# A change to a kernel

A Trainium2 kernel in raw Bass. Each change is traced through the code before it is run; then its result is given, and at the end why.

## The inputs

From the reference program:

~~~python
kernel_name = 'mk_prb_d1_jaxref_r8_83dc16'
~~~

The reference program's inputs, by name, type and shape:

~~~text
L0_attn_hidden_states: float32 [4, 1024, 256]
L0_attn_w_q: float32 [256, 256]
L0_attn_w_k: float32 [256, 256]
L0_attn_w_v: float32 [256, 256]
L0_attn_w_o: float32 [256, 256]
L0_attn_eg_w1: float32 [64, 256]
L0_attn_eg_b1: float32 [64]
L0_attn_eg_w2: float32 [1, 64]
L0_attn_eg_b2: float32 [1]
L0_attn_memory_gate: float32 [16]
L0_attn_fine_memories: float32 [4, 16, 16, 16]
L0_attn_fine_memory_norms: float32 [4, 16, 16]
L0_ffn_gate_weight: float32 [8, 256]
L0_ffn_w_gate: float32 [8, 176, 256]
L0_ffn_w_up: float32 [8, 176, 256]
L0_ffn_w_down: float32 [8, 256, 176]
L0_ffn_sw_gate: float32 [352, 256]
L0_ffn_sw_up: float32 [352, 256]
L0_ffn_sw_down: float32 [256, 352]
~~~

## The kernel

This version passes the check below. Parts that the changes do not touch are left out, as marked.

~~~python
import numpy as np
import concourse.bass as bass
from concourse import mybir
from contextlib import ExitStack
F32 = mybir.dt.float32
F32R = mybir.dt.float32r
BF16 = mybir.dt.bfloat16
I32 = mybir.dt.int32
ALU = mybir.AluOpType
ACT = mybir.ActivationFunctionType
AX = mybir.AxisListType
P = 128
B, SEQ, H = 4, 1024, 256
T = B * SEQ
NTA = T // P
NT = SEQ // P
NS = 2
ST = SEQ // NS
TS = ST // P
KC = H // P
NH, HD, NM = 16, 16, 4
HH = NH // KC
HE = HD + 1
E, F, FS = 8, 176, 352
TOP = 2
FC = F // 2
G1 = H // 4
EPS = 1e-6
LN_EPS = 1e-5
NP = NH // 2
PP = NP // KC
MV = NM * (HD + 1) + HE
WN = 2 * HD + 2 * (NM + 1)
SF = (P, P, FS - 2 * P)
SF_ORDER = (2, 0, 1)
NBLK = TOP * T // P + E - 1
UNROLL = 4
SLOTS = -(-(NBLK + 1) // UNROLL) * UNROLL
NI = SLOTS + 8
WUP = KC * E * 2 * F
WQKV = KC * 3 * H
W_PIECE, Q_PIECE = WUP // B, WQKV // B
D_PIECE = E * 2 * H // B
def places(nc, scope):
    def sb(name, shape, dt=F32):
        return scope.enter_context(nc.sbuf_tensor(name, shape, dt))
    def bank(name):
        return scope.enter_context(nc.psum_tensor(name, [P, 512], F32))
    def sem(name):
        return scope.enter_context(nc.semaphore(name))
    return sb, bank, sem
def three(pe, out, a, b, start, stop):
    pe.matmul(out, a[0], b[0], start=start, stop=False)
    pe.matmul(out, a[0], b[1], start=False, stop=False)
    return pe.matmul(out, a[1], b[0], start=False, stop=stop)
def chain(eng, done, before=0):
    links = [0]
    def link(ins):
        links[0] += 1
        ins.then_inc(done, 1)
        eng.wait_ge(done, before + links[0])
    return link, links
TOKEN_LINKS = 15
def tokens_phase(nc, d, c, w):
    with ExitStack() as scope:
        sb, bank, sem = places(nc, scope)
# ... lines 67 to 98 left out
        def carve(buffer, n, m=None):
            size = n * (m or 1)
            part = old[buffer][:, taken[buffer]:taken[buffer] + size]
            taken[buffer] += size
            return part if m is None else part.rearrange("p (n m) -> p n m", m=m)
# ... lines 104 to 133 left out
        POOL_LINKS = 3
        NB = NS * len(SF)
# ... lines 136 to 158 left out
            def tokens(u, index):
                sp.dma_start(x_in[u][:, :, :], x_tok[bass.ds(index, 1), :, :, :]
                             .rearrange("b p t c -> p (b t) c")).then_inc(s_x[u], 16)
# ... lines 162 to 197 left out
        def _(pe):
# ... lines 199 to 202 left out
            with pe.Fori(0, B // 2) as it:
                for u in range(2):
                    b = it * 2 + (2 + u)
                    for s in range(NS):
                        pe.wait_ge(s_xn, b * NT + (s + 1) * TS)
                        for kc in range(KC):
# ... lines 209 to 216 left out
                            mm.then_inc(s_xT, 1)
                    def hidden(k):
                        s, f = k // len(SF), SF_ORDER[k % len(SF)]
                        sup = slice(s * ST, (s + 1) * ST)
# ... lines 221 to 238 left out
                    def logits(s):
                        pe.wait_ge(s_silu, b * NB + s * len(SF) + 1)
                        pe.wait_ge(s_xl, b * NS * KC + KC + s + 1)
                        if s:
                            pe.wait_ge(s_lg, b * NS + s)
                        for j in range(TS):
                            mm = pe.matmul(ps_a[s][:, j * E:(j + 1) * E],
                                           logitT[SF[2]:SF[2] + E, j * P:(j + 1) * P],
                                           c["ident"][SF[2]:SF[2] + E, SF[2]:SF[2] + E],
                                           start=True, stop=True)
                        mm.then_inc(s_lgT, 1)
                    def down(s):
                        pe.wait_ge(s_hl, b * NB + (s + 1) * len(SF))
                        for j in range(TS):
                            if j % 2 == 0:
                                pe.wait_ge(s_base, b * 2 * NS + 2 * s + j // 2 - 1)
                            for f in range(len(SF)):
                                mm = three(pe, ps_y[j // 2][:, (j % 2) * H:(j % 2 + 1) * H],
                                           [hT[i][0:SF[f], f, j * P:(j + 1) * P] for i in range(2)],
                                           [sd[i][0:SF[f], f, :] for i in range(2)],
                                           f == 0, f == len(SF) - 1)
                            if j % 2:
                                mm.then_inc(s_y, 1)
# ... lines 262 to 289 left out
            def normed(b, u, stored):
                act.wait_ge(s_rstd, b + 1)
                act.wait_ge(s_xst[u], stored)
                for t in range(NT):
                    act.activation(xn[u][:, t, :], x_in[u][:, t, :], ACT.Identity,
                                   bias=shift[:, t:t + 1], scale=rstd[:, t:t + 1]).then_inc(s_xn, 1)
# ... lines 296 to 305 left out
                    def silu_of(k):
                        s, f = k // len(SF), SF_ORDER[k % len(SF)]
                        act.wait_ge(s_g, b * NB + k + 1)
                        act.wait_ge(s_gu, b * NB + k - 1)
                        ins = act.activation(silu[0:SF[f], k % 2, :], ps_g[k % 2][0:SF[f], :], ACT.Silu)
                        if f == 2:
                            act.wait_ge(s_lgT, b * NS + s)
                            ins = act.activation(logitT[SF[2]:SF[2] + E, :],
                                                 ps_g[k % 2][SF[2]:SF[2] + E, :], ACT.Copy)
                        ins.then_inc(s_silu, 1)
                    def high(k):
                        s, f = k // len(SF), SF_ORDER[k % len(SF)]
                        act.wait_ge(s_gu, b * NB + k + 1)
                        act.wait_ge(s_y, b * 2 * NS + 2 * s)
                        act.activation(hT[0][0:SF[f], f, :], hf[0:SF[f], k % 2, :], ACT.Copy).then_inc(s_hh, 1)
                    def logits_out(s):
                        act.wait_ge(s_lgT, b * NS + s + 1)
                        act.wait_ge(s_slot, b)
                        act.activation(logit[:, s * TS:(s + 1) * TS, :],
                                       ps_a[s][:, 0:TS * E].rearrange("p (t e) -> p t e", e=E),
                                       ACT.Copy).then_inc(s_lg, 1)
# ... lines 327 to 356 left out
            def norm_stats(b, u, loaded):
                dve.wait_ge(s_x[u], loaded)
                dve.wait_ge(s_xn, b * NT)
                for t in range(NT):
                    ins = dve.bn_stats(stats[:, t, :], x_in[u][:, t, :])
                ins.then_inc(s_st, 1)
                dve.wait_ge(s_st, b + 1)
                dve.memset(tick[:, :], 0.0)
                for t in range(NT):
                    ins = dve.bn_aggr(meanvar[:, t, :], stats[:, t, :])
                ins.then_inc(s_mv, 1)
            norm_stats(2, 0, 32)
            dve.wait_ge(c["s_load"], c["n_load"] * 16)
            dve.tensor_copy(before_bf[:, :], c["before"][:, :]).then_inc(s_pro, 1)
# ... lines 371 to 383 left out
                    def rows_of(k):
                        f = SF_ORDER[k % len(SF)]
                        dve.wait_ge(s_silu, b * NB + k + 1)
                        dve.wait_ge(s_u, b * NB + k + 1)
                        dve.wait_ge(s_hl, b * NB + k - 1)
                        dve.tensor_tensor(hf[0:SF[f], k % 2, :], ps_u[k % 2][0:SF[f], :],
                                          silu[0:SF[f], k % 2, :], ALU.mult).then_inc(s_gu, 1)
                    def low(k):
                        f = SF_ORDER[k % len(SF)]
                        dve.wait_ge(s_hh, b * NB + k + 1)
                        dve.tensor_tensor(hT[1][0:SF[f], f, :], hf[0:SF[f], k % 2, :],
                                          hT[0][0:SF[f], f, :].bitcast(F32), ALU.subtract).then_inc(s_hl, 1)
                    def residual(s):
                        for j in range(2):
                            dve.wait_ge(s_y, b * 2 * NS + 2 * s + j + 1)
                            dve.wait_ge(s_bst[s], b * 16)
                            t = s * TS + 2 * j
                            dve.tensor_tensor(base_sb[:, s, 2 * j:2 * j + 2, :],
                                              ps_y[j][:, :].rearrange("p (t n) -> p t n", n=H),
                                              x_in[u][:, t:t + 2, :], ALU.add).then_inc(s_base, 1)
# ... lines 404 to 419 left out
                    def over_experts(x):
                        return x.unsqueeze(2).broadcast_to([P, NT, E])
# ... lines 422 to 468 left out
            def per_block(x):
                return x.unsqueeze(1).broadcast_to([P, NI, E])
# ... lines 471 to 525 left out
            def scale_and_shift(b):
                link, links = chain(pool, s_pool, b * POOL_LINKS)
                pool.wait_ge(s_mv, b + 1)
                link(pool.tensor_tensor(varp[:, :], meanvar[:, :, 1], ln_eps[:, :], ALU.add))
                link(pool.tensor_tensor(rstd[:, :], varp[:, :], half_neg[:, :], ALU.pow))
                link(pool.tensor_tensor(shift[:, :], meanvar[:, :, 0], neg[:, :], ALU.mult))
                pool.tensor_tensor(shift[:, :], shift[:, :], rstd[:, :], ALU.mult).then_inc(s_rstd, 1)
# ... lines 533 to 548 left out
TABLE_LINKS = 0
def experts_phase(nc, d, c, w):
    with ExitStack() as scope:
        sb, bank, sem = places(nc, scope)
# ... lines 553 to 578 left out
        def _(sp):
            def numbers(j, buf):
                at = sp.value_load(c["start"][0:1, j], min_val=0, max_val=E * T - P)
                sp.dma_start(g_i[buf][:, :], d["lists"][bass.ds(at, P), :]).then_inc(s_gi[buf], 16)
# ... lines 583 to 587 left out
            with sp.Fori(0, SLOTS // UNROLL) as it:
                for u in range(UNROLL):
                    n = it * UNROLL + (u + 4)
                    q = u % 2
                    sp.wait_ge(s_ga[(u + 2) % UNROLL], it * 16 + (16 if u < 2 else 32))
                    numbers(bass.ds(n + 2, 1), (u + 2) % UNROLL)
                    sp.wait_ge(s_y, n - 1)
# ... lines 595 to 599 left out
            for q in range(2):
                sp.wait_ge(s_yst[q], 16 + 8 * SLOTS + (16 if q == 0 else 0))
            for i in range(UNROLL):
                sp.wait_ge(s_gi[i], 16 * (SLOTS // UNROLL + 1 + (i < 2)))
        @block.tensor
        def _(pe):
            def transposed(j_buf, q):
                for kc in range(KC):
                    mm = pe.transpose(ps_x[q][:, kc * P:(kc + 1) * P], xg[j_buf][:, kc * P:(kc + 1) * P],
                                      c["ident"][:, :])
                mm.then_inc(s_xT, 1)
# ... lines 611 to 614 left out
            def down(at_dn, n, q):
                pe.wait_ge(s_hl, n - 1)
                pe.wait_ge(s_y, n - 3)
                for f in range(2):
                    cols = bass.ds(at_dn + f * H, H)
                    mm = three(pe, ps_y[q][:, 0:H], [hb[q][i][:, f, :] for i in range(2)],
                               [w["wd"][i][:, cols] for i in range(2)], f == 0, f == 1)
                mm.then_inc(s_dn, 1)
            with pe.Fori(0, SLOTS // UNROLL) as it:
                word = pe.value_load(c["pack"][0:1, bass.ds(it, 1)], min_val=0, max_val=E ** (UNROLL + 2) - 1)
                def columns(j):
                    expert = word // E ** (j + 2) % E
                    return expert * (2 * F), expert * (2 * H)
                at = [columns(-2), columns(-1), columns(0)]
                for u in range(UNROLL):
# ... lines 630 to 639 left out
                    if u < UNROLL - 1:
                        at.append(columns(u + 1))
                    pe.wait_ge(s_ga[(u + 2) % UNROLL], it * 16 + (16 if u < 2 else 32))
                    transposed((u + 2) % UNROLL, q)
                    down(at_dn, n, q)
# ... lines 645 to 654 left out
            def high_tokens(q):
                act.activation(xb[q][0][:, :, :], ps_x[q][:, 0:H].rearrange("p (k n) -> p k n", k=KC),
                               ACT.Copy).then_inc(s_xh, 1)
# ... lines 658 to 686 left out
            def result(n, q, stored):
                dve.wait_ge(s_dn, n - 1)
                dve.wait_ge(s_yst[q], stored)
                dve.tensor_copy(y_sb[q][:, :], ps_y[q][:, 0:H]).then_inc(s_y, 1)
# ... lines 691 to 707 left out
        def _(pool):
# ... lines 709 to 712 left out
            def fetch(buf, seen, loaded):
                pool.wait_ge(s_gi[buf], loaded)
                pool.wait_ge(s_tick, seen - 1)
                pool.tensor_tensor(tick_e[:, :], c["lane"][:, :], c["lane"][:, :],
                                   ALU.add).then_inc(s_tick, 1)
                pool.indirect_dma_start(xg[buf][:, :], None, d["xn"],
                                        bass.IndirectOffsetOnAxis(ap=g_i[buf][:, :], axis=0)
                                        ).then_inc(s_ga[buf], 16)
# ... lines 721 to 724 left out
            with pool.Fori(0, SLOTS // UNROLL) as it:
                for u in range(UNROLL):
                    n = it * UNROLL + (u + 4)
                    pool.wait_ge(s_xT, n + 2)
                    fetch((u + 1) % UNROLL, n + 6, it * 16 + (32 if u < UNROLL - 1 else 48))
            for i in range(UNROLL):
                pool.wait_ge(s_ga[i], 16 * (SLOTS // UNROLL + 1 + (i < 1)))
def attention_order():
    fill = {t: [] for t in range(NT)}
    fill[0] = [("k", 0, 1, 0), ("split", 0, 1, 0), ("v", 0, 4, 0)]
    fill[1] = [("k", 0, 1, 1), None, ("v", 0, 5, 0)]
    fill[2] = [("split", 0, 1, 1), None, ("v", 0, 6, 0)]
    fill[3] = [None, None, ("v", 0, 7, 0)]
    fill[4] = [("xT", 1, 0, 0), ("xT", 1, 0, 1), ("q", 1, 0, 0), ("q", 1, 0, 1)]
    fill[5] = [("k", 1, 0, 0), ("split", 1, 0, 0), ("k", 1, 0, 1)]
    fill[6] = [("split", 1, 0, 1), ("v", 1, 0, 0), ("v", 1, 1, 0)]
    fill[7] = [("v", 1, 2, 0), ("v", 1, 3, 0)]
    order = [("norms", 0, 0, 0)]
    for t in range(NT):
        more = fill[t] + [None] * 4
        order += [("scores", 0, t, 0), ("scores", 0, t, 1)]
        if t:
            order.append(("fine", 0, t - 1, 0))
        else:
            order.append(("mean", 0, 0, 0))
        order += [("coarseT", 0, t, 0), ("scores", 0, t, 2), ("scores", 0, t, 3)]
        if t:
            order.append(("fine", 0, t - 1, 1))
        order += [("hidden", 0, t, 0), more[0], ("keys", 0, t, 0)]
        if t > 1:
            order.append(("oproj", 0, t - 2, 0))
        if t < NT - 1:
            order.append(("norms", 0, t + 1, 0))
        if t == 0:
            order.append(("weights", 0, 0, 0))
        order += [more[1], ("local", 0, t, 0), more[2], ("gate", 0, t, 0)]
        if t < NT - 1:
            order.append(("state", 0, t, 0))
        order.append(more[3])
        if t:
            order.append(("outT", 0, t - 1, 0))
    last = NT - 1
    order += [("xT", 1, 1, 0), ("fine", 0, last, 0), ("xT", 1, 1, 1), ("fine", 0, last, 1),
              ("oproj", 0, last - 1, 0), ("q", 1, 1, 0), ("q", 1, 1, 1), ("outT", 0, last, 0),
              ("oproj", 0, last, 0)]
    return [x for x in order if x]
ATT_ORDER = attention_order()
NR = 8
RING = [x for x in ATT_ORDER if x[0] not in ("weights", "split")]
TURN = {use: n for n, use in enumerate(RING)}
def attention_phase(nc, d, c, w):
    with ExitStack() as scope:
        sb, bank_, sem = places(nc, scope)
        x_in = sb("xn_in", [P, NT, H])
        xT = [sb(f"a_xT{i}", [P, KC, ST], F32R) for i in range(2)]
        sqT, skT = sb("sqT", [P, KC, SEQ]), sb("skT", [P, KC, SEQ])
        v1 = sb("v1", [P, NT, NH, HE])
        keep, gate = sb("keep", [P, NH]), sb("gate_s", [P, NH])
        half_b2 = sb("half_b2", [P, 1])
        ones = sb("ones", [P, P])
        q_st = sb("q_st", [P, NP, SEQ], F32R)
        k_st = sb("k_st", [P, NP, SEQ], F32R)
        parts = {what: [sb(f"{what}_part{i}", [P, KC, ST], F32R) for i in range(2)] for what in ("q", "k")}
        mem = sb("mem_all", [P, NP, MV])
        mem_part = [sb(f"mem_part{i}", [P, NP, MV], F32R) for i in range(2)]
        fine_st = sb("fine_st", [P, NP, NM, 2, HD], F32R)
        coarse_st = sb("coarse_st", [P, NP, WN], F32R)
        norm_bd = sb("norm_bd", [P, KC, PP, NM, 2])
        alive = sb("alive", [P, NM + 1])
        nsum = sb("nsum", [P, NM + 1])
        elu_e, elu_r = sb("elu_e", [P, 2, ST]), sb("elu_r", [P, 2, ST])
        qsum, qtot, qmean = sb("qsum", [P, KC, NS]), sb("qtot", [P, KC]), sb("qmean", [P, KC, P])
        mw, mw_m = sb("mw", [P, NP, NM, 2]), sb("mw_m", [P, 2, NP, 2])
        probs = sb("probs", [P, 4, 4, P])
        k_tok = sb("k_tok", [P, H])
        state, kvm = sb("state", [P, KC, HH * HE]), sb("kvm", [P, KC, HH * HE])
        den = sb("den", [P, NH])
        rn_of = [sb(f"rn{q}", [P, NP, NM + 1, 2]) for q in range(2)]
        local, coarseT = sb("local", [P, H]), sb("coarseT", [P, KC, P])
        coarse_of = [sb(f"coarse{q}", [P, H]) for q in range(2)]
        hid, e_t = sb("hid", [G1, P]), sb("e_t", [P, 3])
        coef, coef_c = sb("coef", [P, NP, NM, 2]), sb("coef_c", [P, NH])
        rest = sb("rest", [P, H])
        prod, part = sb("prod", [P, NP, NM, 2 * HD]), sb("part", [P, NP, 2, 2 * HD])
        att = sb("att", [P, H])
        attT = [sb(f"attT{q}", [P, KC, P]) for q in range(2)]
        from_b, cw_b = sb("from_b", [P, TOP, NT], I32), sb("cw_b", [P, TOP, NT])
        yg = [sb(f"yg{i}", [P, TOP, H]) for i in range(4)]
        tick_a = sb("tick_a", [P, 1])
        total = sb("total", [P, NT, H])
        low_rows = probs[:, :, :, :].rearrange("p a b c -> p (a b c)")[:, 0:NP * MV]
        ring = [bank_(f"a_ring{i}") for i in range(NR)]
        s_gexp, s_nsum, s_pro, s_ones, s_pdve = (
            sem("a_gexp"), sem("a_nsum"), sem("a_pro"), sem("a_ones"), sem("a_pdve"))
        s_dve, s_pool = sem("a_dve"), sem("a_pool")
        s_tick, s_qtot = sem("a_tick"), sem("a_qtot")
        s_ga = [sem(f"a_ga{i}") for i in range(4)]
        s_x, s_bx, s_out, s_fb, s_yc, s_ysum, s_sum = (
            sem("a_x"), sem("a_bx"), sem("a_out"), sem("a_fb"), sem("a_yc"), sem("a_ysum"),
            sem("a_sum"))
        ready = {name: sem(f"a_ps_{name}") for name in
                 ("xT", "q", "v", "mean", "k", "norms", "keys", "scores", "outT", "coarseT",
                  "hidden", "local", "gate", "state", "fine", "oproj")}
        s_xh, s_xl, s_v = sem("a_xh"), sem("a_xl"), sem("a_v")
        s_elu, s_elu_used, s_sq, s_sk = sem("a_elu"), sem("a_elu_used"), sem("a_sq"), sem("a_sk")
        s_ph, s_pl, s_st = ({what: sem(f"a_{n}_{what}") for what in ("q", "k")} for n in ("ph", "pl", "st"))
        s_mem, s_mh, s_zero = sem("a_mem"), sem("a_mh"), sem("a_zero")
        s_qmean, s_mean, s_mx, s_mexp = sem("a_qmean"), sem("a_mean"), sem("a_mx"), sem("a_mexp")
        s_ktok, s_probs, s_kvm, s_state, s_local = (
            sem("a_ktok"), sem("a_probs"), sem("a_kvm"), sem("a_state"), sem("a_local"))
        s_coarse, s_coarseT, s_hid, s_e, s_prod = (
            sem("a_coarse"), sem("a_coarseT"), sem("a_hid"), sem("a_e"), sem("a_prod"))
        s_rest, s_att, s_attT = sem("a_rest"), sem("a_att"), sem("a_attT")
        DVE_LINKS, POOL_LINKS = 78, 25
# ... lines 839 to 845 left out
        STACKED = 16 * 3 * NP
        per_batch += [(s_ph[what], NS) for what in "qk"] + [(s_pl[what], NS) for what in "qk"]
        per_batch += [(s_st[what], NS * STACKED) for what in "qk"]
        stage_times = {
            "xT": NS * KC, "q": NS * KC, "v": NT, "mean": 1, "k": NS * KC, "norms": NT, "keys": NT,
            "scores": 4 * NT, "outT": NT, "coarseT": NT, "hidden": NT, "local": NT, "gate": NT,
            "state": NT - 1, "fine": KC * NT, "oproj": NT}
        per_batch += [(ready[name], n) for name, n in stage_times.items()]
        elus = [(x[0], x[2], x[3]) for x in ATT_ORDER if x[0] in ("q", "k") and x[1] == 1]
        elus += [(x[0], x[2], x[3]) for x in ATT_ORDER if x[0] in ("q", "k") and x[1] == 0]
        elu_turn = {x: i for i, x in enumerate(elus)}
        last_reader = {
            "xT": s_xl, "q": s_elu, "k": s_elu, "v": s_v, "mean": s_mean, "norms": s_coarse,
            "keys": s_ktok, "scores": s_probs, "outT": s_attT, "coarseT": s_coarseT, "hidden": s_hid,
            "local": s_local, "gate": s_e, "state": s_kvm, "fine": s_prod, "oproj": s_sum}
        def nth(name, n, j):
            return {"xT": n * KC + j, "q": n * KC + j, "k": n * KC + j, "scores": 4 * n + j,
                    "fine": KC * n + j}.get(name, n) + 1
        def read_count(b, name, n, j):
            if name in ("q", "k"):
                return b * len(elus) + elu_turn[(name, n, j)] + 1
            return b * stage_times[name] + nth(name, n, j)
        def bank(name, n, j):
            return ring[[TURN[x] for x in RING if x[0] == name and x[2:] == (n, j)][0] % NR]
        def use_bank(pe, b, item, items):
            n = TURN[item]
            before = [(k, b) for k in range(n - NR, -1, -NR)]
            k = n + NR * ((len(RING) - 1 - n) // NR)
            before += [(k, b - 1)]
            while k - NR > n:
                k -= NR
                before += [(k, b - 1)]
            for k, bb in before:
                name, off, m, j = RING[k]
                if bb is b and RING[k] not in items:
                    continue
                at = read_count(bb + off, name, m, j)
                if not isinstance(at, int) or at > 0:
                    pe.wait_ge(last_reader[name], at)
                break
            return ring[n % NR]
        x_src = d["xn"].rearrange("(b t p) c -> b p t c", t=NT, p=P)
        base_src = d["base"].rearrange("(b t p) c -> b p t c", t=NT, p=P)
        out_v = d["out"].rearrange("(b s t p) c -> b s p t c", s=NS, t=TS, p=P)
        first = [x for x in ATT_ORDER if x[1] == 1]
        final = [x for x in ATT_ORDER if x[1] == 0]
        def over_batches(eng, walk):
            walk(0, first)
            with eng.Fori(1, B) as b:
                walk(b, ATT_ORDER)
            walk(B, final)
        block = scope.enter_context(nc.Block())
        @block.sync
        def _(sp):
            def fetch(b):
                sp.dma_start(x_in[:, :, :], x_src[bass.ds(b - 1, 1), :, :, :].rearrange("b p t c -> p (b t) c")
                             ).then_inc(s_x, 16)
            def stack(what, b, s):
                to = {"q": q_st, "k": k_st}[what]
                sp.wait_ge(s_pl[what], b * NS + s + 1)
                sp.wait_ge(ready["fine"], (b - 1) * KC * NT + (s + 1) * KC * TS)
                for g in range(PP):
                    for r in range(2):
                        for slot, i in enumerate((0, 1, 0) if what == "q" else (0, 0, 1)):
                            sp.dma_start(to[64 * r + HD * slot:64 * r + HD * (slot + 1), g:NP:PP,
                                            s * ST:(s + 1) * ST].bitcast(F32),
                                         parts[what][i][(2 * g + r) * HD:(2 * g + r + 1) * HD, :, :].bitcast(F32)
                                         ).then_inc(s_st[what], 16)
            def rest_of(b, more):
                sp.wait_ge(s_out, b * 16 * NS)
                sp.dma_start(total[:, :, :], base_src[bass.ds(b - 1, 1), :, :, :]
# ... lines 917 to 934 left out
            sp.wait_ge(s_zero, 2)
            for what in "qk":
                stack(what, 1, 0)
            with sp.Fori(1, B) as b:
                rest_of(b, True)
            rest_of(B, False)
            sp.wait_ge(s_out, (B + 1) * NS * 16)
        @block.tensor
        def _(pe):
            pe.wait_ge(s_ones, 1)
            for m in range(KC):
                mm = pe.matmul(ring[NR - 1][:, 0:NM], ones[:, :], c["norms"][:, m, :],
                               start=(m == 0), stop=(m == KC - 1))
            mm.then_inc(s_nsum, 1)
            pe.wait_ge(s_pro, 1)
            def walk(b, items):
                for item in items:
                    what, off, n, j = item
                    if what in ("weights", "split"):
                        continue
                    bb, t = b + off, n
                    tok = slice(t * P, (t + 1) * P)
                    ps = use_bank(pe, b, item, items)
                    if what == "xT":
                        pe.wait_ge(s_x, bb * 16 + 16)
                        for i in range(TS):
                            mm = pe.transpose(ps[:, i * P:(i + 1) * P],
                                              x_in[:, n * TS + i, j * P:(j + 1) * P], c["ident"][:, :])
                    elif what in ("q", "k"):
                        pe.wait_ge(s_xl, bb * NS * KC + (n + 1) * KC)
                        for kc in range(KC):
                            at = kc * 3 * H + (what == "k") * H + j * P
                            mm = three(pe, ps[:, :], [w["wqkv"][i][:, at:at + P] for i in range(2)],
                                       [xT[i][:, kc, :] for i in range(2)],
                                       kc == 0, kc == KC - 1)
                    elif what == "v":
                        pe.wait_ge(s_xl, bb * NS * KC + (t // TS + 1) * KC)
                        for kc in range(KC):
# ... lines 973 to 989 left out
                    elif what == "scores":
                        pe.wait_ge(s_st["k"], b * NS * STACKED + (t // TS + 1) * STACKED)
                        rows = slice(64 * (j % 2), 64 * (j % 2) + 3 * HD)
                        for i in range(PP):
                            g = (j // 2) * PP + i
                            mm = pe.matmul(ps[:, i * P:(i + 1) * P], k_st[rows, g, tok], q_st[rows, g, tok],
                                           start=True, stop=True)
                    elif what == "outT":
                        pe.wait_ge(s_att, b * NT + t + 1)
                        for m in range(KC):
                            mm = pe.transpose(ps[:, m * P:(m + 1) * P], att[:, m * P:(m + 1) * P], c["ident"][:, :])
                    elif what == "oproj":
                        pe.wait_ge(s_attT, b * NT + t + 1)
                        for m in range(KC):
                            mm = pe.matmul(ps[:, 0:H], attT[t % 2][:, m, :], c["wo"][:, m, :],
                                           start=(m == 0), stop=(m == KC - 1))
                    elif what == "coarseT":
                        pe.wait_ge(s_coarse, b * NT + t + 1)
                        for m in range(KC):
                            mm = pe.transpose(ps[:, m * P:(m + 1) * P], coarse_of[t % 2][:, m * P:(m + 1) * P],
                                              c["ident"][:, :])
                    elif what == "hidden":
                        pe.wait_ge(s_coarseT, b * NT + t + 1)
                        for m in range(KC):
                            mm = pe.matmul(ps[0:G1, 0:P], c["w1"][:, m, :], coarseT[:, m, :],
                                           start=(m == 0), stop=(m == KC - 1))
                    elif what == "local":
                        pe.wait_ge(s_v, b * NT + t + 1)
                        if t:
                            pe.wait_ge(s_state, b * (NT - 1) + t)
                            for m in range(KC):
                                pe.matmul(ps[:, m * HH * HE:(m + 1) * HH * HE], sqT[:, m, tok], state[:, m, :],
                                          start=(m == 0), stop=False)
                        for g in range(4):
                            pe.wait_ge(s_probs, b * NT * 4 + t * 4 + g + 1)
                            for i in range(4):
                                h = 2 * ((g // 2) * PP + i) + g % 2
                                mm = pe.matmul(ps[:, h * HE:(h + 1) * HE], probs[:, g, i, :], v1[:, t, h, :],
                                               start=(t == 0 and g == 0 and i == 0), stop=(g == 3 and i == 3))
                    elif what == "gate":
                        pe.wait_ge(s_hid, b * NT + t + 1)
                        mm = pe.matmul(ps[:, 0:1], hid[:, :], c["w2"][:, :], start=True, stop=True)
                    elif what == "state":
                        pe.wait_ge(s_ktok, b * NT + t + 1)
                        for m in range(KC):
                            mm = pe.matmul(ps[:, m * HH * HE:(m + 1) * HH * HE], k_tok[:, m * P:(m + 1) * P],
                                           v1[:, t, m * HH:(m + 1) * HH, :], start=True, stop=True)
                    elif what == "fine":
                        for i in range(PP):
                            g = j * PP + i
                            mm = pe.matmul(ps[:, i * P:(i + 1) * P], q_st[:, g, tok], fine_st[:, g, :, :, :],
                                           start=True, stop=True)
                    mm.then_inc(ready[what], 1)
            over_batches(pe, walk)
        @block.scalar
        def _(act):
            act.activation(keep[:, :], c["gate"][:, :], ACT.Exp, scale=-1.0).then_inc(s_gexp, 1)
            act.wait_ge(s_pro, 1)
            def walk(b, items):
                for what, off, n, j in items:
                    bb, t = b + off, n
                    if what == "split":
                        name = "qk"[j]
                        act.wait_ge({"q": s_sq, "k": s_sk}[name], bb * NS * KC + (n + 1) * KC)
                        act.wait_ge(s_st[name], (bb * NS + n) * STACKED)
                        act.activation(parts[name][0][:, :, :],
                                       {"q": sqT, "k": skT}[name][:, :, n * ST:(n + 1) * ST],
                                       ACT.Copy).then_inc(s_ph[name], 1)
                        continue
                    if what not in ("xT", "q", "k", "v", "keys", "outT", "coarseT", "hidden", "gate", "mean"):
                        continue
                    if what == "outT":
                        act.wait_ge(s_fb, b + 1)
                        act.wait_ge(s_ga[t % 4], (b - 1) * 32 * TOP + 16 * TOP * (t // 4 + 1))
                        for k in range(TOP):
                            ins = act.activation(yg[t % 4][:, k, :], yg[t % 4][:, k, :], ACT.Copy,
                                                 scale=cw_b[:, k, t:t + 1])
                        ins.then_inc(s_yc, 1)
                    ps = bank(what, n, j)
                    act.wait_ge(s_mx if what == "mean" else ready[what],
                                b + 1 if what == "mean" else bb * stage_times[what] + nth(what, n, j))
                    if what == "xT":
                        act.wait_ge(ready["v"], bb * NT + n * TS)
                        act.activation(xT[0][:, j, :], ps[:, :], ACT.Copy).then_inc(s_xh, 1)
                    elif what in ("q", "k"):
                        i = elu_turn[(what, n, j)]
                        act.wait_ge(s_elu_used, bb * len(elus) + i - 1)
                        act.activation(elu_e[:, i % 2, :], ps[:, :], ACT.Exp)
                        act.activation(elu_r[:, i % 2, :], ps[:, :], ACT.Relu).then_inc(s_elu, 1)
                    elif what == "v":
                        act.activation(v1[:, t, :, 0:HD], ps[:, 0:H].rearrange("p (h e) -> p h e", e=HD),
                                       ACT.Copy).then_inc(s_v, 1)
                    elif what == "mean":
                        act.activation(mw[:, :, :, :], mw[:, :, :, :], ACT.Exp).then_inc(s_mexp, 1)
                    elif what == "keys":
                        act.wait_ge(ready["state"], b * (NT - 1) + t)
                        act.activation(k_tok[:, :], ps[:, 0:H], ACT.Copy).then_inc(s_ktok, 1)
                    elif what == "outT":
                        act.wait_ge(ready["oproj"], b * NT + t - 1)
                        act.activation(attT[t % 2][:, :, :], ps[:, 0:H].rearrange("p (k n) -> p k n", k=KC),
                                       ACT.Copy).then_inc(s_attT, 1)
                    elif what == "coarseT":
                        act.wait_ge(ready["hidden"], b * NT + t)
                        act.activation(coarseT[:, :, :], ps[:, 0:H].rearrange("p (k n) -> p k n", k=KC),
                                       ACT.Copy).then_inc(s_coarseT, 1)
                    elif what == "hidden":
                        act.wait_ge(ready["gate"], b * NT + t)
                        act.activation(hid[:, :], ps[0:G1, 0:P], ACT.Relu, bias=c["b1"][:, 0:1]).then_inc(s_hid, 1)
                    elif what == "gate":
                        act.wait_ge(s_rest, b * NT + t)
                        act.activation(e_t[:, 0:1], ps[:, 0:1], ACT.Tanh,
                                       bias=half_b2[:, 0:1], scale=0.5).then_inc(s_e, 1)
            over_batches(act, walk)
        @block.vector
        def _(dve):
# ... lines 1105 to 1128 left out
            for r in range(2):
# ... lines 1130 to 1132 left out
                for to, a, z in ((fine_st[:, :, :, r, :], 0, NM * HD),
                                 (coarse_st[:, :, r * HD:(r + 1) * HD], NM * (HD + 1), MV - 1)):
                    shape = (lambda x: x[:, :, a:z].rearrange("p g (n e) -> p g n e", e=HD)) if a == 0 else (
                        lambda x: x[:, :, a:z])
                    dve.tensor_tensor(to, shape(hi), shape(lo), ALU.add)
                of_norms = coarse_st[:, :, 2 * HD:WN].rearrange("p g (n r) -> p g n r", r=2)
                dve.tensor_tensor(of_norms[:, :, 0:NM, r], hi[:, :, NM * HD:NM * (HD + 1)],
                                  lo[:, :, NM * HD:NM * (HD + 1)], ALU.add)
                link(dve.tensor_tensor(of_norms[:, :, NM, r], hi[:, :, MV - 1], lo[:, :, MV - 1], ALU.add))
            dve.wait_ge(s_nsum, 1)
            link(dve.tensor_copy(nsum[:, 0:NM], ring[NR - 1][:, 0:NM]))
            link(dve.tensor_reduce(nsum[:, NM:NM + 1], nsum[:, 0:NM], AX.X, ALU.add))
            dve.tensor_scalar(alive[:, :], nsum[:, :], EPS, None, ALU.is_ge).then_inc(s_pro, 1)
            dve.wait_ge(s_pro, 1)
            def walk(b, items):
                link, links = chain(dve, s_dve, b * DVE_LINKS)
                for what, off, n, j in items:
                    bb, t = b + off, n
                    if what in ("v", "coarseT", "keys", "hidden", "outT"):
                        continue
                    if what == "split":
                        name = "qk"[j]
                        dve.wait_ge(s_ph[name], bb * NS + n + 1)
                        dve.tensor_tensor(parts[name][1][:, :, :],
                                          {"q": sqT, "k": skT}[name][:, :, n * ST:(n + 1) * ST],
                                          parts[name][0][:, :, :].bitcast(F32), ALU.subtract
                                          ).then_inc(s_pl[name], 1)
                        continue
                    ps = bank(what, n, j) if what != "weights" else None
                    rn, coarse = rn_of[t % 2], coarse_of[t % 2]
                    if what == "xT":
                        dve.wait_ge(s_xh, bb * NS * KC + n * KC + j + 1)
                        dve.tensor_tensor(xT[1][:, j, :], ps[:, :], xT[0][:, j, :].bitcast(F32),
                                          ALU.subtract).then_inc(s_xl, 1)
# ... lines 1167 to 1187 left out
                    elif what == "mean":
                        by_memory = mw[:, :, :, :].rearrange("p g n r -> p g r n")
                        dve.wait_ge(ready["mean"], b + 1)
                        dve.tensor_copy(mw[:, :, :, :].rearrange("p g n r -> p (g n r)"),
                                        ps[:, 0:KC * NM * HH]).then_inc(s_mean, 1)
                        dve.wait_ge(s_mean, b + 1)
                        link(dve.tensor_reduce(mw_m[:, 0, :, :], by_memory, AX.X, ALU.max))
# ... lines 1195 to 1209 left out
                    elif what == "norms":
                        dve.wait_ge(ready["norms"], b * NT + t + 1)
                        both = ps[:, 0:NP * WN].rearrange("p (g w) -> p g w", g=NP)
                        link(dve.tensor_scalar(rn[:, :, :, :].rearrange("p g n r -> p g (n r)"),
                                               both[:, :, 2 * HD:], EPS, None, ALU.max))
                        link(dve.reciprocal(rn[:, :, :, :], rn[:, :, :, :]))
                        link(dve.tensor_scalar(rn[:, :, NM, :], rn[:, :, NM, :], alive[:, NM:NM + 1],
                                               None, ALU.mult))
                        dve.wait_ge(ready["coarseT"], b * NT + t - 1)
                        dve.wait_ge(s_rest, b * NT + t - 1)
                        dve.tensor_tensor(coarse[:, :].rearrange("p (g r e) -> p g r e", r=2, e=HD),
# ... lines 1221 to 1223 left out
                    elif what == "scores":
                        dve.wait_ge(ready["scores"], b * 4 * NT + 4 * t + j + 1)
                        dve.wait_ge(ready["local"], b * NT + t)
                        dve.tensor_tensor(probs[:, j, :, :], ps[:, :].rearrange("p (h i) -> p h i", i=P),
                                          c["causal"][:, :].unsqueeze(1).broadcast_to([P, 4, P]),
                                          ALU.mult).then_inc(s_probs, 1)
                    elif what == "local":
                        heads = ps[:, 0:NH * HE].rearrange("p (h e) -> p h e", e=HE)
                        dve.wait_ge(ready["local"], b * NT + t + 1)
                        link(dve.tensor_scalar(den[:, :], heads[:, :, HD], EPS, None, ALU.max))
                        link(dve.reciprocal(den[:, :], den[:, :]))
                        link(dve.tensor_tensor(den[:, :], den[:, :], keep[:, :], ALU.mult))
                        dve.tensor_tensor(local[:, :].rearrange("p (h e) -> p h e", e=HD), heads[:, :, 0:HD],
                                          den[:, :].unsqueeze(2).broadcast_to([P, NH, HD]),
                                          ALU.mult).then_inc(s_local, 1)
                    elif what == "gate":
                        dve.wait_ge(s_e, b * NT + t + 1)
# ... lines 1241 to 1248 left out
                        link(dve.tensor_tensor(rest[:, :].rearrange("p (h e) -> p h e", e=HD),
                                               coarse[:, :].rearrange("p (h e) -> p h e", e=HD),
                                               coef_c[:, :].unsqueeze(2).broadcast_to([P, NH, HD]), ALU.mult))
                        dve.wait_ge(s_local, b * NT + t + 1)
                        dve.tensor_tensor(rest[:, :], rest[:, :], local[:, :], ALU.add).then_inc(s_rest, 1)
                    elif what == "state":
                        dve.wait_ge(ready["state"], b * (NT - 1) + t + 1)
                        kv = kvm if t else state
                        if t == 0:
                            dve.wait_ge(ready["local"], b * NT)
                        else:
                            dve.wait_ge(ready["local"], b * NT + t + 1)
                        ins = dve.tensor_tensor(kv[:, :, :].rearrange("p k (h e) -> p k h e", e=HE),
                                                ps[:, 0:KC * HH * HE].rearrange("p (k h e) -> p k h e", k=KC, e=HE),
# ... lines 1263 to 1266 left out
                        if t:
                            dve.tensor_tensor(state[:, :, :], state[:, :, :], kvm[:, :, :],
                                              ALU.add).then_inc(s_state, 1)
                        else:
                            dve.sem_inc(s_state, 1)
                    elif what == "fine":
# ... lines 1273 to 1276 left out
                        dve.tensor_tensor(prod[:, half, :, :].rearrange("p g n (r e) -> p (g n r) e", e=HD),
                                          ps[:, :].rearrange("p (m e) -> p m e", e=HD),
                                          coef[:, half, :, :].rearrange("p g n r -> p (g n r)").unsqueeze(2)
                                          .broadcast_to([P, PP * NM * 2, HD]), ALU.mult).then_inc(s_prod, 1)
                    elif what == "oproj":
                        dve.wait_ge(ready["oproj"], b * NT + t + 1)
# ... lines 1283 to 1287 left out
        def _(pool):
            for signal, count in per_batch + [(s_elu_used, 2 * NS * KC)]:
                pool.sem_inc(signal, count)
            for r in range(2):
                pool.memset(q_st[64 * r + 2 * HD:64 * (r + 1), :, :].bitcast(F32), 0.0).then_inc(s_zero, 1)
                pool.wait_ge(s_zero, r + 1)
            def walk(b, items):
                if items is first:
                    return
                link, links = chain(pool, s_pool, b * POOL_LINKS)
                for i in range(4):
                    pool.wait_ge(s_ga[i], (b - 1) * 32 * TOP)
                pool.wait_ge(s_yc, b * NT)
                link(pool.tensor_copy(from_b[:, :, :], c["from"][:, :, bass.ds((b - 1) * NT, NT)]))
                pool.tensor_copy(cw_b[:, :, :], c["cw"][:, :, bass.ds((b - 1) * NT, NT)]).then_inc(s_fb, 1)
                def fetch(t):
                    pool.wait_ge(s_tick, b * NT + t)
                    pool.tensor_tensor(tick_a[:, :], c["lane"][:, :], c["lane"][:, :],
                                       ALU.add).then_inc(s_tick, 1)
                    for k in range(TOP):
                        pool.indirect_dma_start(
                            yg[t % 4][:, k, :], None, d["grouped_y"],
                            bass.IndirectOffsetOnAxis(ap=from_b[:, k, t:t + 1], axis=0)).then_inc(s_ga[t % 4], 16)
                pool.wait_ge(s_ysum, b * NT)
                for t in range(4):
                    fetch(t)
                for what, _, t, j in [x for x in items if x[1] == 0]:
                    if what == "outT":
                        pool.wait_ge(s_bx, b * 16 + 16)
                        pool.wait_ge(s_yc, b * NT + t + 1)
                        link(pool.tensor_tensor(yg[t % 4][:, 0, :], yg[t % 4][:, 0, :], yg[t % 4][:, 1, :], ALU.add))
                        pool.tensor_tensor(total[:, t, :], total[:, t, :], yg[t % 4][:, 0, :],
                                           ALU.add).then_inc(s_ysum, 1)
                        if t < 4:
                            pool.wait_ge(s_ysum, b * NT + t + 1)
                            fetch(t + 4)
                    elif what == "fine" and j == KC - 1:
                        pool.wait_ge(s_prod, b * KC * NT + KC * (t + 1))
                        pool.wait_ge(s_rest, b * NT + t + 1)
                        link(pool.tensor_tensor(part[:, :, :, :], prod[:, :, 0:2, :], prod[:, :, 2:4, :], ALU.add))
                        pool.wait_ge(ready["outT"], b * NT + t)
                        link(pool.tensor_tensor(att[:, :].rearrange("p (g n) -> p g n", g=NP),
                                                part[:, :, 0, :], part[:, :, 1, :], ALU.add))
                        pool.tensor_tensor(att[:, :], att[:, :], rest[:, :], ALU.add).then_inc(s_att, 1)
                assert links[0] == POOL_LINKS, links[0]
# ... lines 1333 to 1360 left out
def kernel(**inputs):
# ... lines 1362 to 1365 left out
    def chunks(x):
        return np.stack([x[k * P:(k + 1) * P] for k in range(KC)], 1)
    def stacked(x):
        x = x.reshape(NP, 2, 1, HD, -1).transpose(1, 2, 3, 0, 4)
        return np.broadcast_to(x, (2, 4, HD, NP, x.shape[-1])).reshape(P, -1)
# ... lines 1371 to 1404 left out
    d = {k: nc.dram_tensor("in_" + k, v.shape, mybir.dt.from_np(v.dtype), kind="ExternalInput").ap()
         for k, v in arrays.items()}
    d["lists"] = nc.dram_tensor("d_lists", (E * T, 1), I32, kind="Internal").ap()
    for name, rows in (("xn", T), ("base", T), ("grouped_y", (SLOTS + 1) * P)):
        d[name] = nc.dram_tensor("d_" + name, (rows, H), F32, kind="Internal").ap()
    d["out"] = nc.dram_tensor("out", (T, H), F32, kind="ExternalOutput").ap()
# ... lines 1411 to 1413 left out
OUTPUTS=['out']
~~~

## The check

Each version is built for the chip and then run in the instruction-level simulator with its race detector on. The run must end, and the outputs must be finite and agree with the reference within bounds. A version can fail by a data race, a semaphore race, a deadlock, NaN or inf, wrong values, a read of memory that it has not written, or a refusal by the build. The simulator fills memory that was never written with NaN and refuses most reads of bytes that still belong to an earlier tile. The race detector takes semaphore waits and drains, with what follows from them, as order. Queue order serves between TensorE's matmuls and transposes, except in the row-tile case below; on another engine it does not order a compute instruction's write after an earlier compute instruction's read, whatever the distance. It also counts as data races, when nothing orders them, two engines on one PSUM bank and 32-partition quadrant, reads included; two matmuls from different row tiles of one tiling mode into one bank and quadrant; and two Pool instructions in which different Q7 cores both read or both write the same 16 partitions, the cores being counted from each operand's start partition. A wait on an engine's compute instruction covers its earlier compute instructions. Most reads of SBUF or PSUM bytes last written under another tensor's name are refused, padding included.

## Change 1, to the kernel above

~~~diff
--- before.py
+++ after.py
@@ -747,14 +747,15 @@
             order.append(("fine", 0, t - 1, 0))
         else:
             order.append(("mean", 0, 0, 0))
-        order += [("coarseT", 0, t, 0), ("scores", 0, t, 2), ("scores", 0, t, 3)]
+        order += [("coarseT", 0, t, 0), ("scores", 0, t, 2), ("heads", 0, t, 0), ("scores", 0, t, 3)]
         if t:
             order.append(("fine", 0, t - 1, 1))
-        order += [("hidden", 0, t, 0), more[0], ("keys", 0, t, 0)]
+        order += [("heads", 0, t, 1), ("hidden", 0, t, 0), more[0]]
+        if t < NT - 1:
+            order.append(("norms", 0, t + 1, 0))
+        order += [("heads", 0, t, 2), ("keys", 0, t, 0)]
         if t > 1:
             order.append(("oproj", 0, t - 2, 0))
-        if t < NT - 1:
-            order.append(("norms", 0, t + 1, 0))
         if t == 0:
             order.append(("weights", 0, 0, 0))
         order += [more[1], ("local", 0, t, 0), more[2], ("gate", 0, t, 0)]
@@ -770,7 +771,7 @@
     return [x for x in order if x]
 ATT_ORDER = attention_order()
 NR = 8
-RING = [x for x in ATT_ORDER if x[0] not in ("weights", "split")]
+RING = [x for x in ATT_ORDER if x[0] not in ("weights", "split", "heads")]
 TURN = {use: n for n, use in enumerate(RING)}
 def attention_phase(nc, d, c, w):
     with ExitStack() as scope:
@@ -947,6 +948,21 @@
                                start=(m == 0), stop=(m == KC - 1))
             mm.then_inc(s_nsum, 1)
             pe.wait_ge(s_pro, 1)
+            def local_heads(b, t, g):
+                ps = bank("local", t, 0)
+                if g == 0:
+                    pe.wait_ge(s_v, b * NT + t + 1)
+                    if t:
+                        pe.wait_ge(s_state, b * (NT - 1) + t)
+                        for m in range(KC):
+                            pe.matmul(ps[:, m * HH * HE:(m + 1) * HH * HE], sqT[:, m, t * P:(t + 1) * P],
+                                      state[:, m, :], start=(m == 0), stop=False)
+                pe.wait_ge(s_probs, b * NT * 4 + t * 4 + g + 1)
+                for i in range(4):
+                    h = 2 * ((g // 2) * PP + i) + g % 2
+                    mm = pe.matmul(ps[:, h * HE:(h + 1) * HE], probs[:, g, i, :], v1[:, t, h, :],
+                                   start=(t == 0 and g == 0 and i == 0), stop=(g == 3 and i == 3))
+                return mm
             def walk(b, items):
                 for item in items:
                     what, off, n, j = item
@@ -954,7 +970,12 @@
                         continue
                     bb, t = b + off, n
                     tok = slice(t * P, (t + 1) * P)
-                    ps = use_bank(pe, b, item, items)
+                    if what == "heads":
+                        if j == 0:
+                            use_bank(pe, b, ("local", off, n, 0), items)
+                        local_heads(b, n, j)
+                        continue
+                    ps = use_bank(pe, b, item, items) if what != "local" else bank("local", n, 0)
                     if what == "xT":
                         pe.wait_ge(s_x, bb * 16 + 16)
                         for i in range(TS):
@@ -1014,18 +1035,7 @@
                             mm = pe.matmul(ps[0:G1, 0:P], c["w1"][:, m, :], coarseT[:, m, :],
                                            start=(m == 0), stop=(m == KC - 1))
                     elif what == "local":
-                        pe.wait_ge(s_v, b * NT + t + 1)
-                        if t:
-                            pe.wait_ge(s_state, b * (NT - 1) + t)
-                            for m in range(KC):
-                                pe.matmul(ps[:, m * HH * HE:(m + 1) * HH * HE], sqT[:, m, tok], state[:, m, :],
-                                          start=(m == 0), stop=False)
-                        for g in range(4):
-                            pe.wait_ge(s_probs, b * NT * 4 + t * 4 + g + 1)
-                            for i in range(4):
-                                h = 2 * ((g // 2) * PP + i) + g % 2
-                                mm = pe.matmul(ps[:, h * HE:(h + 1) * HE], probs[:, g, i, :], v1[:, t, h, :],
-                                               start=(t == 0 and g == 0 and i == 0), stop=(g == 3 and i == 3))
+                        mm = local_heads(b, t, 3)
                     elif what == "gate":
                         pe.wait_ge(s_hid, b * NT + t + 1)
                         mm = pe.matmul(ps[:, 0:1], hid[:, :], c["w2"][:, :], start=True, stop=True)
@@ -1148,7 +1158,7 @@
                 link, links = chain(dve, s_dve, b * DVE_LINKS)
                 for what, off, n, j in items:
                     bb, t = b + off, n
-                    if what in ("v", "coarseT", "keys", "hidden", "outT"):
+                    if what in ("v", "coarseT", "keys", "hidden", "outT", "heads"):
                         continue
                     if what == "split":
                         name = "qk"[j]
~~~

### Trace

1. The diff, hunk by hunk.
 - `attention_order`: adds `("heads", 0, t, 0)` between scores 2 and scores 3, `("heads", 0, t, 1)` before `hidden`, and `("heads", 0, t, 2)` before `keys`. It moves `norms` of t+1 from after `oproj` to before `keys`.
 - `RING`: "heads" is filtered out, so turns and banks count only the other items. The `norms` move shifts turns.
 - PE helper `local_heads(b, t, g)`: touches the local PSUM bank, `sqT`, `state`, `probs[:, g]` and `v1`, and waits on `s_v`, `s_state` and `s_probs`.
 - PE walk: for "heads" with j == 0 it calls `use_bank` for the local item. For "local" it takes `bank("local", n, 0)` with no wait.
 - PE "local" body: becomes `mm = local_heads(b, t, 3)`.
 - DVE walk: skips "heads".

2. Do the other engines tolerate the new item? The ACT walk drops names outside its tuple ("split" is handled before it). The pool walk acts only on "outT" and "fine". The DVE walk now has "heads" in its skip tuple. `elus`, `first` and `final` select by name or offset, and heads have offset 0. The link counts 78 and 25 stay as they were, because no link is added. This closes.

3. Are all four groups still computed once? Heads 0, 1 and 2 issue g = 0, 1, 2 and "local" issues g = 3. The state product is under `g == 0`. Only "local" reaches `mm.then_inc(ready[what], 1)`, since heads `continue`. So `ready["local"]` still rises by one per t, with g = 3 last in PE order. For t = 0 the start flag falls on g 0, i 0. For t > 0 it falls on m 0. By the Trainium skill's PSUM page, `first_mm` clears bits only in the output's own bank and the quadrants written, so matmuls into other banks between the groups do not disturb the accumulation, provided that no other item uses this bank meanwhile. Totals and flags close.

4. Are the operands there when heads 0 runs? For t > 0 the wait is `s_state >= b*7 + t`, met by the state item of t-1 in the previous round. `state` is rewritten by round t only after `ready["local"]` reaches b*8+t+1 (for t = 0, b*8, and heads do not read it then). `s_v >= b*8+t+1`: v(0,4) is placed in round 0, v(0,5) in round 1, v(0,6) in round 2 and v(0,7) in round 3, so tokens 4 to 7 come in time. `probs[:, g]` is guarded by `s_probs >= b*32 + 4t + g + 1`. Groups 0, 1 and 2 are behind scores items already issued. These close.

5. Does moving `norms` t+1 create a DVE stall? With its own t equal to t+1, the waits besides the one on `ready["norms"]` are `coarseT >= b*8 + t` and `s_rest >= b*8 + t`, which need only rounds up to t-1. `rn_of` and `coarse_of` alternate, so the buffer of round t is left alone. The PE part of norms is left out; the move passes only `keys` and `oproj`, plus `weights` when t is 0. No printed line is upset.

6. The bank wait. `use_bank` for turn n waits for the reader of turn n-8. Previously everything of turn n-8 had been issued when turn n was opened. Now the bank is opened at heads 0, ahead of scores 3. Question: can turn n-8 of "local" be an item not yet issued? That needs eight ring items between heads 0 and local.

7. Round 0. Ring turns: norms0 0, scores0 1, scores1 2, mean 3, coarseT 4, scores2 5, scores3 6, hidden 7, k(0,1,1,0's first entry) 8, norms1 9, keys 10, local 11 (`weights` and `split` are not in the ring). n-8 = 3 is mean, issued before heads 0. The wait is `s_mean >= b*8... ` in form; the exact value needs correcting.

8. Correction to step 7: the k entry is `("k", 0, 1, 0)`, and `stage_times["mean"]` is 1, so the wait is `s_mean >= b + 1`. DVE raises that from the mean copy, whose `ready["mean"]` is already signalled by PE. Round 0 goes through.

9. Rounds 1 to 3, items between heads 0 and local:
 - t = 1: scores3, fine(0,1), hidden, k, norms2, keys. Six items, so n-7 is scores2 and n-8 is coarseT(1), already issued.
 - t = 2: scores3, fine(1,1), hidden, norms3, keys, oproj0 (more[0] is a split). Six again, with coarseT(2) at n-8.
 - t = 3: scores3, fine(2,1), hidden, norms4, keys, oproj1. Six again.
 Each waits on ACT's `s_coarseT` copy, whose inputs PE has issued. None stalls.

10. Round 4. `fill[4] = [("xT", 1, 0, 0), ("xT", 1, 0, 1), ...]`, so more[0] and more[1] are both ring items. Between heads 0 and local: scores3 (n-8), fine(3,1) (n-7), hidden (n-6), xT(1,0,0) (n-5), norms5 (n-4), keys (n-3), oproj2 (n-2), xT(1,0,1) (n-1). That is eight. Turn n-8 is `("scores", 0, 4, 3)`, which stands after heads 0 in `ATT_ORDER`.

11. The value waited for. In the loop walk `items` is `ATT_ORDER`, so `RING[k] not in items` is false and the first entry of `before` is used. `read_count(b, "scores", 4, 3)` = b*32 + (16 + 3 + 1) = b*32 + 20, and `last_reader["scores"]` is `s_probs`. PE therefore waits at heads 0 of round 4 for `s_probs >= b*32 + 20`, 52 in batch 1.

12. Can anything else supply it? By the numbering of the scores waits, each batch starts from b*32. By scores 2 of round 4 DVE has made 16 + 3 = 19 increments, giving b*32 + 19. The twentieth is the probs write for scores 3, behind `dve.wait_ge(ready["scores"], b*4*NT + 4*t + j + 1)` = b*32 + 20. That signal comes from the PE matmuls of scores(4,3), which PE issues only after the wait at heads 0. PE waits for DVE and DVE for PE: a closed cycle. It is met in the first pass, b = 1, and does not depend on timing.

13. The remaining rounds. t = 5: scores3, fine, hidden, k, norms6, keys, oproj3, with more[1] a split: seven, n-8 = scores2, safe. t = 6: more[0] is a split and more[1] is v: seven. t = 7: both are v but there is no norms: seven. `walk(0, first)` holds no heads. Only round 4 has the cycle.

14. Could a race come earlier? In rounds 0 to 3 the local bank is taken after its previous reader's semaphore, and the six or fewer ring items issued while it is open hold turns n-6 to n-1, hence other banks. DVE's read of local waits for `ready["local"]`, raised after g = 3. `sqT` half 0 is refilled only from q items of offset 1, after local of round 4. No earlier fault shows in the printed lines.

15. Weighing: the cycle at round 4 of batch 1 is certain on every schedule, and nothing printed precedes it. The forecast is a hang, PE stopped on `s_probs >= 52` with 51 reached.

Verdict before the run: it deadlocks (chance of passing: 3 in 100).

### Result

The version deadlocked.

~~~text
DeadlockException: Deadlock detected!
simulate(): machine quiescent with 5 timeline(s) still parked — deadlock:
  Core 0: PE waits for DVE, DVE waits for PE.
  The program has branches, so an instruction said to be still to come may never run.
  Core 0: PE is stuck at I-3694 (EventSemaphore, just before kernel.py:958): a_probs (Sem227) is 51 and must be >= 52. DVE I-5785 (TensorTensor, kernel.py:1237) adds 1 on each pass of its loop, and DVE is stuck in that loop at I-6206; 63 more instructions would add to it.
  Core 0: DVE is stuck at I-6206 (EventSemaphore, just before kernel.py:1237): a_ps_scores (Sem197) is 51 and must be >= 52. PE I-3128 (Matmult, kernel.py:1016) adds 1 on each pass of its loop, and PE is stuck in that loop at I-3694; 63 more instructions would add to it.
  Core 0: ACT is stuck at I-5303 (EventSemaphore, just before kernel.py:1107): a_ps_hidden (Sem200) is 12 and must be >= 13. PE I-3198 (Matmult, kernel.py:1035) adds 1 on each pass of its loop, and PE is stuck in that loop at I-3694; 15 more instructions would add to it.
  Core 0: SP is stuck at I-2859 (DMACopy, kernel.py:929): a_sum (Sem189) is 10 and must be >= 12. DVE I-6054 (TensorTensor, kernel.py:1294) adds 1 on each pass of its loop, and DVE is stuck in that loop at I-6206; 15 more instructions would add to it.
  Core 0: PL is stuck at I-7303 (EventSemaphore, just before kernel.py:1337): a_prod (Sem235) is 23 and must be >= 24. DVE I-5923 (TensorTensor, kernel.py:1287) adds 1 on each pass of its loop, and DVE is stuck in that loop at I-6206; 31 more instructions would add to it.
~~~

## Trying a fix

Steps 10 to 12 found it: PE is held at `a_probs` 51 of 52, and DVE at `a_ps_scores` 51 of 52. The local bank must be opened after scores 3. Placing heads 0 directly after it leaves seven ring items before local in round 4.

~~~diff
--- before.py
+++ after.py
@@ -748,5 +748,5 @@
         else:
             order.append(("mean", 0, 0, 0))
-        order += [("coarseT", 0, t, 0), ("scores", 0, t, 2), ("heads", 0, t, 0), ("scores", 0, t, 3)]
+        order += [("coarseT", 0, t, 0), ("scores", 0, t, 2), ("scores", 0, t, 3), ("heads", 0, t, 0)]
         if t:
             order.append(("fine", 0, t - 1, 1))
~~~

At heads 0 of round 4, scores 3 is already issued, so DVE can bring `s_probs` to 52. Every other round has at most six ring items between. `RING`, its turns and the link counts stay as they are, and heads 0 to 2 still run before local. The remaining risk is a fault in rounds 5 to 7 that the deadlock hid, or a left-out wait in PE's `norms`; the printed lines show neither. Chance of passing: 90 in 100.

The patched version passed the check.

The run confirms that heads 0 behind scores 3 ends the deadlock in every batch; the patched version was not run on a chip. It cures the fault. It gives up issuing heads 0 ahead of scores 3 in all eight rounds, though only round 4 needed it. "The local bank must be opened after scores 3" is too strong: with `("xT", 1, 0, 1)` placed behind local instead, seven ring items would also lie between.

## Why change 1 failed

The rule is in the code: `use_bank` makes PE wait for the last reader of the bank's previous user, so that user must already have been issued on PE. With `NR = 8`, at most seven ring items may lie between the opening and the item's own turn. Before change 1, `use_bank` ran at local itself, after all of them. A chip would hang too (not run): the cycle is in the kernel's own semaphores, and the Trainium skill's page on debugging hangs lists unsatisfiable waits as a cause.

The trace in hindsight. The forecast before the first run was right, and steps 10 to 12 decided it. Step 5 is false where it says the move "passes only `keys` and `oproj`, plus `weights` when t is 0": `norms` was already appended before `weights`, so it passes only keys, and oproj when t > 1. Step 7's label for the k entry and its mean value are set right in step 8. The counts for the other rounds hold when recounted: five in round 0, six in rounds 1 to 3, seven in rounds 5 to 7. Steps 5 and 14 lean partly on left-out lines, namely the norms matmuls and the writer of `sqT`. The first result settles that PE gets through rounds 0 to 3 of batch 1. The patched version's pass shows that the earlier `norms` upsets no left-out line in the check.

To carry over. When a use of a rotating PSUM bank is opened earlier in the issue order but keeps its old turn, count for every round the ring items between the new opening point and the old one. If the count reaches the ring size, the engine waits for the reader of something that it has not yet issued.
